# Moving the degree, scaled-adjacency and transition-transpose stages of a software-pipelined two-layer graph kernel by one iteration, and giving both adjacency transposes one PSUM bank

A Trainium2 kernel in raw Bass, reviewed for correctness before it was run.

## The reference

~~~python
import numpy as np
import jax
import jax.numpy as jnp
def _softmax(x, axis=-1):
    return jax.nn.softmax(x, axis=axis)
def _gelu(x):
    return jax.nn.gelu(x, approximate=True)
def _silu(x):
    return jax.nn.silu(x)
def _sigmoid(x):
    return jax.nn.sigmoid(x)
def _layernorm(x, axis=-1, eps=1e-05):
    m = jnp.mean(x, axis=axis, keepdims=True)
    v = jnp.var(x, axis=axis, keepdims=True)
    return (x - m) / jnp.sqrt(v + eps)
def _scatter_add(tgt, idx, src, axis=0):
    return tgt.at[idx].add(src)
def _segment_sum(src, seg, n):
    return jax.ops.segment_sum(src, seg, n)
kernel_name = 'mk_adj_resnorm_d2_adj_r2_fb0e44'
def setup_inputs(seed: int=0):
    np.random.seed(seed)
    _w = jnp.asarray
    def _rec_inputs():
        import jax
        import jax.numpy as jnp
        _gk = jax.random.key(seed)
        x = -0.0002928 + 1 * jax.random.normal(jax.random.fold_in(_gk, 1), (32, 256, 256), jnp.float32)
        _w = (1.0 + jnp.arange(256, dtype=jnp.float32)) ** (-0.5)
        _w = _w / _w.mean()
        _pij = jnp.clip(0.015625 * _w[:, None] * _w[None, :], 0.0, 1.0)
        _a = jax.random.uniform(jax.random.fold_in(_gk, 2), (32, 256, 256)) < _pij
        _a = jnp.logical_or(_a, jnp.swapaxes(_a, -1, -2))
        _a = jnp.logical_or(_a, jnp.eye(256, dtype=bool))
        _af = _a.astype(jnp.float32)
        _af = _af * jax.random.uniform(jax.random.fold_in(_gk, 3), (32, 256, 256), jnp.float32, 0.05, 1)
        adj = _af
        return (x, adj)
    x, adj = _rec_inputs()
    def _L0_gnn_setup():
        import jax, jax.numpy as jnp
        import numpy as np
        B, N, DIN, DOUT, K = (4, 1024, 256, 256, 3)
        key = jax.random.key(seed)
        ks = jax.random.split(key, 8)
        X = jax.random.normal(ks[0], (B, N, DIN), dtype=jnp.float32)
        A = jax.random.uniform(ks[1], (B, N, N), dtype=jnp.float32)
        Wv = jax.random.normal(ks[2], (DIN, DOUT), dtype=jnp.float32) * 0.02
        bv = jax.random.normal(ks[3], (DOUT,), dtype=jnp.float32) * 0.02
        aw = jax.random.normal(ks[4], (2 * DOUT, 1), dtype=jnp.float32) * 0.05
        ab = jax.random.normal(ks[5], (1,), dtype=jnp.float32) * 0.05
        Wk = jax.random.normal(ks[6], (K, DIN, DOUT), dtype=jnp.float32) * 0.02
        bk = jax.random.normal(ks[7], (K, DOUT), dtype=jnp.float32) * 0.02
        return {'X': X, 'A': A, 'Wv': Wv, 'bv': bv, 'aw': aw, 'ab': ab, 'Wk': Wk, 'bk': bk}
    _L0_gnn_all = _L0_gnn_setup()
    _L0_gnn_in = {k: v for k, v in _L0_gnn_all.items() if k in ('Wv', 'bv', 'aw', 'ab', 'Wk', 'bk')}
    del _L0_gnn_all
    def _L1_gnn_setup():
        import jax, jax.numpy as jnp
        import numpy as np
        EPS = 1e-06
        key = jax.random.key(seed)
        k1, k2, k3 = jax.random.split(key, 3)
        B, N, F, O = (8, 2048, 256, 256)
        x = jax.random.normal(k1, (B, N, F), dtype=jnp.float32)
        adj = jax.random.uniform(k2, (B, N, N), dtype=jnp.float32)
        W = jax.random.normal(k3, (O, 2 * F), dtype=jnp.float32) * (1.0 / np.sqrt(2 * F))
        return {'x': x, 'adj': adj, 'W': W}
    _L1_gnn_all = _L1_gnn_setup()
    _L1_gnn_in = {k: v for k, v in _L1_gnn_all.items() if k in ('W',)}
    del _L1_gnn_all
    return {'x': x, 'adj': adj, 'L0_gnn_Wv': _L0_gnn_in['Wv'], 'L0_gnn_bv': _L0_gnn_in['bv'], 'L0_gnn_aw': _L0_gnn_in['aw'], 'L0_gnn_ab': _L0_gnn_in['ab'], 'L0_gnn_Wk': _L0_gnn_in['Wk'], 'L0_gnn_bk': _L0_gnn_in['bk'], 'L1_gnn_W': _L1_gnn_in['W']}
def reference(x, adj, L0_gnn_Wv, L0_gnn_bv, L0_gnn_aw, L0_gnn_ab, L0_gnn_Wk, L0_gnn_bk, L1_gnn_W):
    import jax
    import jax.numpy as jnp
    def _L0_gnn_ref(X, A, Wv, bv, aw, ab, Wk, bk):
        import jax, jax.numpy as jnp
        import numpy as np
        B, N, DIN, DOUT, K = (4, 1024, 256, 256, 3)
        d = Wv.shape[1]
        Xw = X @ Wv + bv
        sj = Xw @ aw[:d, 0]
        si = Xw @ aw[d:, 0]
        e = jax.nn.leaky_relu(sj[:, None, :] + si[:, :, None] + ab[0], negative_slope=0.2)
        alpha_matrix = A * jnp.exp(e)
        transition = alpha_matrix / (jnp.sum(alpha_matrix, axis=-1, keepdims=True) + 1e-12)
        H = jnp.zeros(X.shape[:-1] + (d,), dtype=X.dtype)
        Xk = X
        for k in range(Wk.shape[0]):
            H = H + Xk @ Wk[k] + bk[k]
            Xk = jnp.einsum('bij,bjd->bid', transition, Xk)
        return jax.nn.relu(H)
    def _L1_gnn_ref(x, adj, W):
        import jax, jax.numpy as jnp
        import numpy as np
        EPS = 1e-06
        deg = jnp.sum(adj, axis=-1, keepdims=True)
        agg = jnp.einsum('bij,bjf->bif', adj, x) / jnp.maximum(deg, EPS)
        cat = jnp.concatenate([x, agg], axis=2)
        out = jnp.einsum('bnf,of->bno', cat, W)
        return jax.nn.relu(out)
    x = _layernorm(x + _L0_gnn_ref(x, adj, L0_gnn_Wv, L0_gnn_bv, L0_gnn_aw, L0_gnn_ab, L0_gnn_Wk, L0_gnn_bk), axis=-1)
    x = _layernorm(x + _L1_gnn_ref(x, adj, L1_gnn_W), axis=-1)
    return x
_drawn_inputs = setup_inputs
def setup_inputs(seed=0):
    import zlib
    import numpy as np
    out = dict(_drawn_inputs(seed))
    spreads = {}
    factors = {'L0_gnn_Wv': 3.249, 'L0_gnn_bv': 8.0, 'L0_gnn_aw': 3.373}
    for name, (base, spread) in spreads.items():
        noise = np.random.default_rng([zlib.crc32(name.encode()), seed]).standard_normal(out[name].shape)
        drawn = base * np.exp(spread * noise) if base else spread * noise
        out[name] = jnp.asarray(drawn.astype(out[name].dtype))
    for name, factor in factors.items():
        out[name] = (out[name] * factor).astype(out[name].dtype)
    return out
~~~

## The kernel before

This version passed the check below.

~~~python
import concourse.bass as bass
from concourse import mybir
from contextlib import ExitStack
def build(nc, x_in, adj_in, wv_in, bv_in, aw_in, ab_in, wk_in, bk_in, w1_in, out):
    f32, f32r = mybir.dt.float32, mybir.dt.float32r
    ALU, ACT, AX = mybir.AluOpType, mybir.ActivationFunctionType, mybir.AxisListType
    GRAPHS, N, D = x_in.shape
    P = 128
    NB = N // P
    DB = D // P
    LN_EPS, SUM_EPS, DEG_EPS, SLOPE = 1e-5, 1e-12, 1e-6, 0.2
    COLS = 4
    SJ, SI, SI_SLOPED = 0, 1, 2
    TILE = 32
    UNROLL = 2
    FIRST_LOOPED = 2
    LOOPED = (GRAPHS - 2 - FIRST_LOOPED) // UNROLL * UNROLL
    BEFORE = list(range(-2, FIRST_LOOPED))
    AFTER = list(range(FIRST_LOOPED + LOOPED, GRAPHS + 2))
    x_rows = x_in.rearrange("g (b p) d -> g p b d", p=P)
    x_tiles = x_in.rearrange("g (q a) (d c b) -> g c a d q b", a=TILE, b=TILE, c=P // TILE)
    adj_rows = adj_in.rearrange("g (b p) d -> g p b d", p=P)
    out_rows = out.rearrange("g (b p) d -> g p b d", p=P)
    def here(base, c):
        return not isinstance(base, int) or 0 <= c < GRAPHS
    def done(base, c):
        return base + (c + 1)
    def landed(base, c, transfers=1):
        return base * (8 * transfers) + 16 * transfers * (c // 2 + 1)
    ctx = ExitStack()
    with ctx:
        def sb(name, shape, dt=f32):
            return ctx.enter_context(nc.sbuf_tensor(name, shape, dt))
        def sem(name):
            return ctx.enter_context(nc.semaphore(name))
        x = sb("x", [P, 2, NB, D])
        xs = sb("xs", [P, 2, DB, N // TILE, TILE])
        xt = sb("xt", [P, DB, N])
        adj = sb("adj", [P, 2, NB, N])
        xt_hi, xt_lo = sb("xt_hi", [P, 2, DB, N], f32r), sb("xt_lo", [P, 2, DB, N], f32r)
        u_hi, u_lo = sb("u_hi", [P, 2, NB, D], f32r), sb("u_lo", [P, 2, NB, D], f32r)
        v_hi, v_lo = sb("v_hi", [P, NB, D], f32r), sb("v_lo", [P, NB, D], f32r)
        tt_hi, tt_lo = sb("tt_hi", [P, NB, N], f32r), sb("tt_lo", [P, NB, N], f32r)
        bt_hi, bt_lo = sb("bt_hi", [P, 2, NB, N], f32r), sb("bt_lo", [P, 2, NB, N], f32r)
        x1t_hi, x1t_lo = sb("x1t_hi", [P, DB, N], f32r), sb("x1t_lo", [P, DB, N], f32r)
        g_hi, g_lo = sb("g_hi", [P, NB, D], f32r), sb("g_lo", [P, NB, D], f32r)
        steep, gentle = sb("steep", [P, NB, N]), sb("gentle", [P, NB, N])
        trans = sb("trans", [P, NB, N])
        badj = sb("badj", [P, NB, N])
        y1 = sb("y1", [P, NB, D])
        x1 = sb("x1", [P, 2, NB, D])
        y2 = sb("y2", [P, NB, D])
        res = sb("res", [P, 2, NB, D])
        scores = sb("scores", [P, NB, COLS])
        row_sum, row_inv = sb("row_sum", [P, NB]), sb("row_inv", [P, NB])
        deg, deg_inv = sb("deg", [P, NB]), sb("deg_inv", [P, NB])
        deg_scratch = sb("deg_scratch", [P, NB, N])
        bn1, bn2 = sb("bn1", [P, NB, 6]), sb("bn2", [P, NB, 6])
        mv1, mv2 = sb("mv1", [P, NB, 2]), sb("mv2", [P, NB, 2])
        ln_var, ln_rstd, ln_shift = (sb(f"ln_{name}", [P, 2, NB]) for name in ("var", "rstd", "shift"))
        w2_hi, w2_lo = sb("w2_hi", [P, DB, D + COLS], f32r), sb("w2_lo", [P, DB, D + COLS], f32r)
        w10_hi, w10_lo = sb("w10_hi", [P, DB, 2 * D], f32r), sb("w10_lo", [P, DB, 2 * D], f32r)
        wax_hi, wax_lo = sb("wax_hi", [P, DB, 2 * D], f32r), sb("wax_lo", [P, DB, 2 * D], f32r)
        wk = sb("wk", [P, 3, DB, D])
        wv = sb("wv", [P, DB, D])
        wcat = sb("wcat", [P, D // P, 2 * D])
        aw = sb("aw", [P, 2, D])
        bv, ab, bk = sb("bv", [P, D]), sb("ab", [P, 1]), sb("bk", [P, 3, D])
        bias01, bias = sb("bias01", [P, D]), sb("bias", [P, D])
        w2s = sb("w2s", [P, DB, COLS])
        score_scratch = sb("score_scratch", [P, 6, D])
        const_parts, score_const = sb("const_parts", [P, 3]), sb("score_const", [P, COLS])
        minus_half, minus_one, ln_eps = sb("minus_half", [P, NB]), sb("minus_one", [P, NB]), sb("ln_eps", [P, NB])
        ident = sb("ident", [P, P])
        def bank(name, shape):
            return ctx.enter_context(nc.psum_tensor(name, shape, f32))
        u_ps = bank("u_ps", [P, 2, 512])
        vh_ps = bank("vh_ps", [P, 2, 512])
        go_ps = bank("go_ps", [P, 2, 512])
        ta_ps = bank("ta_ps", [P, 2, 256])
        tb_ps = bank("tb_ps", [P, 2, 256])
        sj_ps = u_ps[:, :, 384:512]
        v_ps, h_ps = vh_ps[:, :, 0:D], vh_ps[:, :, D:2 * D]
        g_ps, o_ps = go_ps[:, :, 0:D], go_ps[:, :, D:2 * D]
        s_x = [sem(f"s_x{i}") for i in range(2)]
        s_xs = [sem(f"s_xs{i}") for i in range(2)]
        s_adj = [sem(f"s_adj{i}") for i in range(2)]
        s_res = [sem(f"s_res{i}") for i in range(2)]
        s_wk = [sem(f"s_wk{i}") for i in range(3)]
        s_wcat, s_wv, s_const_in, s_bk = sem("s_wcat"), sem("s_wv"), sem("s_const_in"), sem("s_bk")
        s_ident0, s_ident, s_half = sem("s_ident0"), sem("s_ident"), sem("s_half")
        s_wt = sem("s_wt")
        s_whi, s_wlo = sem("s_whi"), sem("s_wlo")
        W2, W2_COLS, W1, W0, WX, WA = range(1, 7)
        s_cols, s_parts, s_const = sem("s_cols"), sem("s_parts"), sem("s_const")
        s_bias01, s_bias = sem("s_bias01"), sem("s_bias")
        p_u, p_sj, p_tt, p_bt = sem("p_u"), sem("p_sj"), sem("p_tt"), sem("p_bt")
        p_v, p_h, p_x1t, p_g, p_o = sem("p_v"), sem("p_h"), sem("p_x1t"), sem("p_g"), sem("p_o")
        a_xt, a_u, a_tt, a_bt = sem("a_xt"), sem("a_u"), sem("a_tt"), sem("a_bt")
        a_v, a_x1t, a_g, a_exp, a_deg = sem("a_v"), sem("a_x1t"), sem("a_g"), sem("a_exp"), sem("a_deg")
        v_xt = sem("v_xt")
        v_u, v_tt, v_bt = sem("v_u"), sem("v_tt"), sem("v_bt")
        v_v, v_x1t, v_g = sem("v_v"), sem("v_x1t"), sem("v_g")
        v_degc, v_deg = sem("v_degc"), sem("v_deg")
        v_alpha, v_sum, v_inv, v_exp = sem("v_alpha"), sem("v_sum"), sem("v_inv"), sem("v_exp")
        v_hb, v_y1, v_mv1 = sem("v_hb"), sem("v_y1"), sem("v_mv1")
        v_y2, v_mv2 = sem("v_y2"), sem("v_mv2")
        g_xt = sem("g_xt")
        g_t, g_badj, g_x1, g_res = sem("g_t"), sem("g_badj"), sem("g_x1"), sem("g_res")
        block = ctx.enter_context(nc.Block())
        @block.sync
        def _(sp):
            def load_x(base, c):
                if here(base, c):
                    if here(base, c - 2):
                        sp.wait_ge(v_y1, done(base, c - 2))
                    sp.dma_start(x[:, c % 2], x_rows[base + c]).then_inc(s_x[c % 2], 16)
            def load_tiles(base, c):
                if here(base, c):
                    if here(base, c - 2):
                        sp.wait_ge(v_xt, done(base, c - 2))
                    for t in range(P // TILE):
                        sp.dma_start(xs[t * TILE:(t + 1) * TILE, c % 2], x_tiles[base + c, t]).then_inc(s_xs[c % 2], 16)
            def load_adj(base, c):
                if not here(base, c):
                    return
                if here(base, c - 2):
                    sp.wait_ge(v_alpha, done(base, c - 2))
                    sp.wait_ge(g_badj, done(base, c - 2))
                sp.dma_start(adj[:, c % 2], adj_rows[base + c]).then_inc(s_adj[c % 2], 16)
            def store(base, c):
                if here(base, c):
                    sp.wait_ge(g_res, done(base, c))
                    sp.dma_start(out_rows[base + c], res[:, c % 2]).then_inc(s_res[c % 2], 16)
            def iteration(base, k):
                load_tiles(base, k + 2)
                load_adj(base, k + 2)
                load_x(base, k + 1)
                store(base, k - 2)
            def load_wk(i):
                sp.dma_start(wk[:, i], wk_in[i].rearrange("(b p) d -> p b d", p=P)).then_inc(s_wk[i], 16)
            load_tiles(0, 0)
            load_wk(2)
            load_adj(0, 0)
            load_tiles(0, 1)
            load_wk(1)
            sp.dma_start(wcat[:], w1_in.rearrange("(b p) f -> p b f", p=P)).then_inc(s_wcat, 16)
            load_wk(0)
            load_adj(0, 1)
            load_x(0, 0)
            for k in BEFORE[2:]:
                iteration(0, k)
            with sp.Fori(0, LOOPED // UNROLL) as group:
                for k in range(FIRST_LOOPED, FIRST_LOOPED + UNROLL):
                    iteration(group * UNROLL, k)
            for k in AFTER:
                iteration(0, k)
            for slot in range(2):
                sp.wait_ge(s_res[slot], landed(0, GRAPHS - 2 + slot))
        @block.gpsimd
        def _(gp):
            nc.gpsimd.memset(ident[:], 0.0).then_inc(s_ident0, 1)
            nc.gpsimd.memset(minus_half[:], -0.5).then_inc(s_half, 1)
            nc.gpsimd.memset(minus_one[:], -1.0).then_inc(s_half, 1)
            nc.gpsimd.memset(ln_eps[:], LN_EPS).then_inc(s_half, 1)
            gp.wait_ge(s_ident0, 1)
            nc.gpsimd.affine_select(out=ident[:], in_=ident[:], compare_op=ALU.not_equal, fill=1.0, base=0,
                                    pattern=[[-1, P]], channel_multiplier=1).then_inc(s_ident, 1)
            gp.wait_ge(s_half, 3)
            def normalise(layer, mv, src, dst, finished):
                nc.gpsimd.tensor_tensor(ln_var[:, layer], mv[:, :, 1], ln_eps[:], ALU.add)
                nc.gpsimd.tensor_tensor(ln_shift[:, layer], mv[:, :, 0], minus_one[:], ALU.mult)
                gp.drain()
                nc.gpsimd.tensor_tensor(ln_rstd[:, layer], ln_var[:, layer], minus_half[:], ALU.pow)
                gp.drain()
                nc.gpsimd.tensor_tensor(ln_shift[:, layer], ln_shift[:, layer], ln_rstd[:, layer], ALU.mult)
                gp.drain()
                for b in range(NB):
                    last = nc.gpsimd.tensor_scalar(dst[:, b], src[:, b], ln_rstd[:, layer, b:b + 1], ln_shift[:, layer, b:b + 1],
                                                   ALU.mult, ALU.add)
                last.then_inc(finished, 1)
            def split_xt(base, c):
                if here(base, c):
                    gp.wait_ge(a_xt, done(base, c))
                    nc.gpsimd.tensor_tensor(xt_lo[:, c % 2], xt[:], xt_hi[:, c % 2].bitcast(f32),
                                            ALU.subtract).then_inc(g_xt, 1)
            def iteration(base, k):
                if here(base, k + 1):
                    gp.wait_ge(v_deg, done(base, k + 1))
                    if here(base, k):
                        gp.wait_ge(p_bt, done(base, k))
                    nc.gpsimd.tensor_tensor(badj[:], adj[:, (k + 1) % 2],
                                            deg_inv[:, :, None].broadcast_to([P, NB, N]), ALU.mult).then_inc(g_badj, 1)
                if here(base, k - 2):
                    gp.wait_ge(v_mv2, done(base, k - 2))
                    if here(base, k - 4):
                        gp.wait_ge(s_res[k % 2], landed(base, k - 4))
                    normalise(1, mv2, y2[:], res[:, k % 2], g_res)
                if k > -1:
                    split_xt(base, k + 2)
                if here(base, k + 1):
                    gp.wait_ge(v_inv, done(base, k + 1))
                    nc.gpsimd.tensor_tensor(trans[:], trans[:], row_inv[:, :, None].broadcast_to([P, NB, N]),
                                            ALU.mult).then_inc(g_t, 1)
                if here(base, k):
                    gp.wait_ge(v_mv1, done(base, k))
                    normalise(0, mv1, y1[:], x1[:, k % 2], g_x1)
            split_xt(0, 0)
            split_xt(0, 1)
            for k in BEFORE[1:]:
                iteration(0, k)
            with gp.Fori(0, LOOPED // UNROLL) as group:
                for k in range(FIRST_LOOPED, FIRST_LOOPED + UNROLL):
                    iteration(group * UNROLL, k)
            for k in AFTER:
                iteration(0, k)
        @block.scalar
        def _(act):
            def high(dst, src, finished):
                nc.scalar.activation(dst, src, ACT.Copy).then_inc(finished, 1)
            act.dma_start(wv[:], wv_in.rearrange("(b p) d -> p b d", p=P)).then_inc(s_wv, 16)
            act.dma_start(aw[:], aw_in.rearrange("(h d) one -> one h d", d=D).broadcast_to([P, 2, D])).then_inc(s_wv, 16)
            act.dma_start(bv[:], bv_in.rearrange("(one d) -> one d", one=1).broadcast_to([P, D])).then_inc(s_const_in, 16)
            act.dma_start(ab[:], ab_in.rearrange("(one d) -> one d", one=1).broadcast_to([P, 1])).then_inc(s_const_in, 16)
            act.dma_start(bk[:], bk_in.rearrange("(one k) d -> one k d", one=1).broadcast_to([P, 3, D])).then_inc(s_bk, 16)
            def exponentials(base, c):
                act.wait_ge(p_sj, done(base, c))
                for b in range(NB):
                    nc.scalar.activation(steep[:, b].rearrange("p (j q) -> p j q", q=P), sj_ps, ACT.Exp,
                                         bias=scores[:, b, SI:SI + 1])
                    last = nc.scalar.activation(gentle[:, b].rearrange("p (j q) -> p j q", q=P), sj_ps, ACT.Exp,
                                                bias=scores[:, b, SI_SLOPED:SI_SLOPED + 1], scale=SLOPE)
                last.then_inc(a_exp, 1)
            def degrees(base, c):
                if here(base, c):
                    act.wait_ge(s_adj[c % 2], landed(base, c))
                    for b in range(NB):
                        last = nc.scalar.activation(deg_scratch[:, b], adj[:, c % 2, b], ACT.Copy,
                                                    accum_out=deg[:, b:b + 1])
                    last.then_inc(a_deg, 1)
            def high_xt(base, c):
                if here(base, c):
                    act.wait_ge(v_xt, done(base, c))
                    high(xt_hi[:, c % 2], xt[:], a_xt)
            def high_u(base, c):
                if here(base, c):
                    act.wait_ge(p_u, done(base, c))
                    high(u_hi[:, c % 2], u_ps[:, :, 0:D], a_u)
            def iteration(base, k):
                if here(base, k):
                    act.wait_ge(p_tt, done(base, k))
                    high(tt_hi[:], tb_ps[:], a_tt)
                    high(bt_hi[:, k % 2], ta_ps[:], a_bt)
                if k != 0:
                    high_u(base, k + 1)
                else:
                    exponentials(base, 1)
                if here(base, k - 1):
                    act.wait_ge(p_x1t, done(base, k - 1))
                    high(x1t_hi[:], ta_ps[:], a_x1t)
                if here(base, k):
                    act.wait_ge(p_v, done(base, k))
                    high(v_hi[:], v_ps, a_v)
                if here(base, k + 1) and k != 0:
                    exponentials(base, k + 1)
                high_xt(base, k + 2)
                if here(base, k - 1):
                    act.wait_ge(p_g, done(base, k - 1))
                    high(g_hi[:], g_ps, a_g)
                degrees(base, k + 2)
            act.wait_ge(s_wk[2], 16)
            high(w2_hi[:, :, 0:D], wk[:, 2], s_whi)
            high_xt(0, 0)
            act.wait_ge(s_cols, 1)
            high(w2_hi[:, :, D:D + COLS], w2s[:], s_whi)
            degrees(0, 0)
            act.wait_ge(s_wk[1], 16)
            high(w10_hi[:, :, 0:D], wk[:, 1], s_whi)
            act.wait_ge(g_xt, done(0, 0))
            high_xt(0, 1)
            high_u(0, 0)
            exponentials(0, 0)
            act.wait_ge(s_wk[0], 16)
            high(w10_hi[:, :, D:2 * D], wk[:, 0], s_whi)
            act.wait_ge(s_wt, 1)
            high(wax_hi[:, :, D:2 * D], v_ps, s_whi)
            high(wax_hi[:, :, 0:D], h_ps, s_whi)
            high_u(0, 1)
            act.wait_ge(v_deg, done(0, 0))
            degrees(0, 1)
            for k in BEFORE[2:]:
                iteration(0, k)
            with act.Fori(0, LOOPED // UNROLL) as group:
                for k in range(FIRST_LOOPED, FIRST_LOOPED + UNROLL):
                    iteration(group * UNROLL, k)
            for k in AFTER:
                iteration(0, k)
        @block.vector
        def _(dve):
            def low(dst, src, hi, finished):
                nc.vector.tensor_tensor(dst, src, hi.bitcast(f32), ALU.subtract).then_inc(finished, 1)
            nc.vector.memset(w2s[:], 0.0).then_inc(s_parts, 1)
            nc.vector.memset(score_const[:], 0.0).then_inc(s_parts, 1)
            dve.wait_ge(s_parts, 2)
            dve.wait_ge(s_wv, 16 * 2)
            for b in range(DB):
                for col in (SJ, SI):
                    nc.vector.scalar_tensor_tensor(score_scratch[:, 2 * b + col], wv[:, b], 1.0, aw[:, col], ALU.mult,
                                                   ALU.mult, accum_out=w2s[:, b, col:col + 1]).then_inc(s_parts, 1)
            dve.wait_ge(s_parts, 2 + 4)
            nc.vector.tensor_scalar(w2s[:, :, SI_SLOPED], w2s[:, :, SI], SLOPE, None, ALU.mult).then_inc(s_cols, 1)
            def score_constant():
                dve.wait_ge(s_const_in, 16 * 2)
                for col in (SJ, SI):
                    nc.vector.scalar_tensor_tensor(score_scratch[:, 4 + col], bv[:], 1.0, aw[:, col], ALU.mult,
                                                   ALU.mult, accum_out=const_parts[:, col:col + 1]).then_inc(s_parts, 1)
                dve.wait_ge(s_parts, 2 + 6)
                nc.vector.scalar_tensor_tensor(score_const[:, SI:SI + 1], const_parts[:, 0:1], ab[:],
                                               const_parts[:, 1:2], ALU.add, ALU.add).then_inc(s_const, 1)
                dve.wait_ge(s_const, 1)
                nc.vector.tensor_scalar(score_const[:, SI_SLOPED:SI_SLOPED + 1], score_const[:, SI:SI + 1], SLOPE,
                                        None, ALU.mult).then_inc(s_const, 1)
                dve.wait_ge(s_const, 2)
            def summed_biases():
                dve.wait_ge(s_bk, 16)
                nc.vector.tensor_tensor(bias01[:], bk[:, 0], bk[:, 1], ALU.add).then_inc(s_bias01, 1)
                dve.wait_ge(s_bias01, 1)
                nc.vector.tensor_tensor(bias[:], bias01[:], bk[:, 2], ALU.add).then_inc(s_bias, 1)
                dve.wait_ge(s_bias, 1)
            def degrees(base, c):
                if here(base, c):
                    if here(base, c - 1):
                        dve.wait_ge(g_badj, done(base, c - 1))
                    dve.wait_ge(a_deg, done(base, c))
                    nc.vector.tensor_scalar(deg_inv[:], deg[:], DEG_EPS, None, ALU.max).then_inc(v_degc, 1)
                    dve.wait_ge(v_degc, done(base, c))
                    nc.vector.reciprocal(deg_inv[:], deg_inv[:]).then_inc(v_deg, 1)
            def split_u(base, c):
                if here(base, c):
                    dve.wait_ge(a_u, done(base, c))
                    nc.vector.tensor_tensor(scores[:], u_ps[:, :, D:D + COLS],
                                            score_const[:, None, :].broadcast_to([P, NB, COLS]), ALU.add)
                    low(u_lo[:, c % 2], u_ps[:, :, 0:D], u_hi[:, c % 2], v_u)
            def transpose_x(base, c):
                if here(base, c):
                    if here(base, c - 1):
                        dve.wait_ge(g_xt, done(base, c - 1))
                    dve.wait_ge(s_xs[c % 2], landed(base, c, P // TILE))
                    nc.vector.transpose(xt[:].rearrange("p d n -> p (d n)"),
                                        xs[:, c % 2].rearrange("p d q b -> p (d q b)")).then_inc(v_xt, 1)
            def edge_weights(base, c):
                if here(base, c):
                    dve.wait_ge(a_exp, done(base, c))
                    nc.vector.tensor_tensor(steep[:], steep[:], gentle[:], ALU.max).then_inc(v_exp, 1)
                    dve.wait_ge(v_exp, done(base, c))
                    for b in range(NB):
                        last = nc.vector.scalar_tensor_tensor(trans[:, b], adj[:, c % 2, b], 1.0, steep[:, b],
                                                              ALU.mult, ALU.mult, accum_out=row_sum[:, b:b + 1])
                    last.then_inc(v_alpha, 1)
            def row_inverse(base, c):
                if here(base, c):
                    dve.wait_ge(v_alpha, done(base, c))
                    nc.vector.tensor_scalar(row_inv[:], row_sum[:], SUM_EPS, None, ALU.add).then_inc(v_sum, 1)
                    dve.wait_ge(v_sum, done(base, c))
                    nc.vector.reciprocal(row_inv[:], row_inv[:]).then_inc(v_inv, 1)
            def statistics(base, c, y, written, bn, mv, finished):
                dve.wait_ge(written, done(base, c))
                for b in range(NB):
                    nc.vector.bn_stats(bn[:, b], y[:, b])
                dve.drain()
                for b in range(NB):
                    last = nc.vector.bn_aggr(mv[:, b], bn[:, b])
                last.then_inc(finished, 1)
            def iteration(base, k):
                degrees(base, k + 1)
                if here(base, k):
                    dve.wait_ge(a_tt, done(base, k))
                    low(tt_lo[:], tb_ps[:], tt_hi[:], v_tt)
                    dve.wait_ge(a_bt, done(base, k))
                    low(bt_lo[:, k % 2], ta_ps[:], bt_hi[:, k % 2], v_bt)
                if here(base, k - 2):
                    dve.wait_ge(p_o, done(base, k - 2))
                    if here(base, k - 3):
                        dve.wait_ge(g_res, done(base, k - 3))
                    nc.vector.scalar_tensor_tensor(y2[:], o_ps, 0.0, x1[:, (k - 2) % 2], ALU.max,
                                                   ALU.add).then_inc(v_y2, 1)
                    statistics(base, k - 2, y2[:], v_y2, bn2[:], mv2[:], v_mv2)
                if k != 0:
                    split_u(base, k + 1)
                else:
                    edge_weights(base, 1)
                if here(base, k - 1):
                    dve.wait_ge(a_x1t, done(base, k - 1))
                    low(x1t_lo[:], ta_ps[:], x1t_hi[:], v_x1t)
                if here(base, k):
                    dve.wait_ge(a_v, done(base, k))
                    low(v_lo[:], v_ps, v_hi[:], v_v)
                transpose_x(base, k + 2)
                if k != 0:
                    edge_weights(base, k + 1)
                if here(base, k - 1):
                    dve.wait_ge(a_g, done(base, k - 1))
                    low(g_lo[:], g_ps, g_hi[:], v_g)
                row_inverse(base, k + 1)
                if here(base, k):
                    dve.wait_ge(p_h, done(base, k))
                    nc.vector.tensor_tensor(y1[:], h_ps, bias[:, None, :].broadcast_to([P, NB, D]),
                                            ALU.add).then_inc(v_hb, 1)
                    dve.wait_ge(v_hb, done(base, k))
                    dve.wait_ge(s_x[k % 2], landed(base, k))
                    nc.vector.scalar_tensor_tensor(y1[:], y1[:], 0.0, x[:, k % 2], ALU.max,
                                                   ALU.add).then_inc(v_y1, 1)
                    statistics(base, k, y1[:], v_y1, bn1[:], mv1[:], v_mv1)
            transpose_x(0, 0)
            dve.wait_ge(s_whi, W2)
            low(w2_lo[:, :, 0:D], wk[:, 2], w2_hi[:, :, 0:D], s_wlo)
            dve.wait_ge(s_whi, W2_COLS)
            low(w2_lo[:, :, D:D + COLS], w2s[:], w2_hi[:, :, D:D + COLS], s_wlo)
            score_constant()
            degrees(0, 0)
            dve.wait_ge(s_whi, W1)
            low(w10_lo[:, :, 0:D], wk[:, 1], w10_hi[:, :, 0:D], s_wlo)
            transpose_x(0, 1)
            split_u(0, 0)
            edge_weights(0, 0)
            row_inverse(0, 0)
            dve.wait_ge(s_whi, W0)
            low(w10_lo[:, :, D:2 * D], wk[:, 0], w10_hi[:, :, D:2 * D], s_wlo)
            dve.wait_ge(s_whi, WA)
            low(wax_lo[:, :, D:2 * D], v_ps, wax_hi[:, :, D:2 * D], s_wlo)
            low(wax_lo[:, :, 0:D], h_ps, wax_hi[:, :, 0:D], s_wlo)
            split_u(0, 1)
            summed_biases()
            for k in BEFORE[2:]:
                iteration(0, k)
            with dve.Fori(0, LOOPED // UNROLL) as group:
                for k in range(FIRST_LOOPED, FIRST_LOOPED + UNROLL):
                    iteration(group * UNROLL, k)
            for k in AFTER:
                iteration(0, k)
        @block.tensor
        def _(pe):
            def product(dst, left, right, b, first):
                left_hi, left_lo = left
                right_hi, right_lo = right
                rows = slice(b * P, (b + 1) * P)
                for lh, rh in ((left_hi, right_lo), (left_lo, right_hi), (left_hi, right_hi)):
                    for kb in range(2):
                        last = nc.tensor.matmul(dst, lh[:, kb, rows], rh[:, kb], start=first, stop=True,
                                                skip_group_check=True)
                        first = False
                return last
            def transposed(dst, src):
                for c in range(2):
                    for r in range(2):
                        last = nc.tensor.transpose(dst[:, c, r * P:(r + 1) * P], src[:, r, c * P:(c + 1) * P],
                                                   ident[:])
                return last
            def u_product(base, c):
                if here(base, c):
                    pe.wait_ge(g_xt, done(base, c))
                    if here(base, c - 1):
                        pe.wait_ge(a_exp, done(base, c - 1))
                    for b in range(NB):
                        last = product(u_ps[:, b, 0:D + COLS], (xt_hi[:, c % 2], xt_lo[:, c % 2]), (w2_hi, w2_lo), b,
                                       True)
                    last.then_inc(p_u, 1)
            def broadcast_sj(base, c):
                if here(base, c):
                    pe.wait_ge(v_u, done(base, c))
                    for b in range(NB):
                        last = nc.tensor.transpose(sj_ps[:, b], scores[:, b, SJ:SJ + 1].broadcast_to([P, P]), ident[:])
                    last.then_inc(p_sj, 1)
            def transpose_b(base, c):
                if here(base, c):
                    pe.wait_ge(g_badj, done(base, c))
                    transposed(ta_ps, badj).then_inc(p_bt, 1)
            def transpose_t(base, c):
                if here(base, c):
                    pe.wait_ge(g_t, done(base, c))
                    transposed(tb_ps, trans).then_inc(p_tt, 1)
            def iteration(base, k):
                if here(base, k):
                    if here(base, k - 1):
                        pe.wait_ge(v_hb, done(base, k - 1))
                    for b in range(NB):
                        product(vh_ps[:, b], (xt_hi[:, k % 2], xt_lo[:, k % 2]), (w10_hi, w10_lo), b, True)
                if k != 0:
                    u_product(base, k + 1)
                else:
                    broadcast_sj(base, 1)
                if here(base, k - 1):
                    pe.wait_ge(g_x1, done(base, k - 1))
                    if here(base, k):
                        pe.wait_ge(v_bt, done(base, k))
                    transposed(ta_ps, x1[:, (k - 1) % 2]).then_inc(p_x1t, 1)
                if here(base, k):
                    pe.wait_ge(v_tt, done(base, k))
                    for b in range(NB):
                        last = product(v_ps[:, b], (tt_hi, tt_lo), (u_hi[:, k % 2], u_lo[:, k % 2]), b, False)
                    last.then_inc(p_v, 1)
                if k != 0:
                    broadcast_sj(base, k + 1)
                if here(base, k - 1):
                    if here(base, k - 2):
                        pe.wait_ge(v_y2, done(base, k - 2))
                    pe.wait_ge(v_x1t, done(base, k - 1))
                    for b in range(NB):
                        last = product(go_ps[:, b], (x1t_hi, x1t_lo), (wax_hi, wax_lo), b, True)
                    last.then_inc(p_g, 1)
                if here(base, k):
                    pe.wait_ge(v_v, done(base, k))
                    for b in range(NB):
                        last = product(h_ps[:, b], (tt_hi, tt_lo), (v_hi, v_lo), b, False)
                    last.then_inc(p_h, 1)
                transpose_b(base, k + 1)
                if here(base, k - 1):
                    pe.wait_ge(v_g, done(base, k - 1))
                    for b in range(NB):
                        last = product(o_ps[:, b], (bt_hi[:, (k - 1) % 2], bt_lo[:, (k - 1) % 2]), (g_hi, g_lo), b,
                                       False)
                    last.then_inc(p_o, 1)
                transpose_t(base, k + 1)
            pe.wait_ge(s_ident, 1)
            pe.wait_ge(s_wlo, W2_COLS)
            u_product(0, 0)
            pe.wait_ge(s_wcat, 16)
            transposed(v_ps, wcat[:, :, 0:D])
            transposed(h_ps, wcat[:, :, D:2 * D]).then_inc(s_wt, 1)
            broadcast_sj(0, 0)
            transpose_b(0, 0)
            u_product(0, 1)
            transpose_t(0, 0)
            pe.wait_ge(s_wlo, WA)
            for k in BEFORE[2:]:
                iteration(0, k)
            with pe.Fori(0, LOOPED // UNROLL) as group:
                for k in range(FIRST_LOOPED, FIRST_LOOPED + UNROLL):
                    iteration(group * UNROLL, k)
            for k in AFTER:
                iteration(0, k)
_INS = ["x", "adj", "L0_gnn_Wv", "L0_gnn_bv", "L0_gnn_aw", "L0_gnn_ab", "L0_gnn_Wk", "L0_gnn_bk", "L1_gnn_W"]
def kernel(**inputs):
    import numpy as np
    import concourse.bacc as bacc
    from concourse.bass_utils import run_bass_kernel_spmd
    nc = bacc.Bacc("TRN2", target_bir_lowering=False, num_devices=1)
    arrays, args = {}, []
    for name in _INS:
        a = np.ascontiguousarray(inputs[name])
        arrays[f"in_{name}"] = a
        args.append(nc.dram_tensor(f"in_{name}", a.shape, mybir.dt.from_np(a.dtype), kind="ExternalInput").ap())
    out = nc.dram_tensor("result", arrays["in_x"].shape, mybir.dt.float32, kind="ExternalOutput").ap()
    build(nc, *args, out)
    r = run_bass_kernel_spmd(nc, [arrays], core_ids=[0])
    return r.results[0]["result"]
~~~

## The change

The change runs `deg_inv`, the scaling by `deg_inv` and the transpose of the second layer's adjacency path in the iteration of their own graph instead of one iteration ahead; ACT's row sums move from two iterations ahead to one. The transition transpose is slotted between the two halves of the `vh_ps` product. Both adjacency transposes now go through `tb_ps`, so `ta_ps` serves only the `x1` transposes and its `v_bt` handshake is dropped. On the vector engine, the layer-2 residual and the tile transpose of `x` move earlier, so that less work queues behind the transition matrix.

~~~diff
--- before.py
+++ after.py
@@ -184,13 +184,13 @@
                     gp.wait_ge(a_xt, done(base, c))
                     nc.gpsimd.tensor_tensor(xt_lo[:, c % 2], xt[:], xt_hi[:, c % 2].bitcast(f32),
                                             ALU.subtract).then_inc(g_xt, 1)
             def iteration(base, k):
-                if here(base, k + 1):
-                    gp.wait_ge(v_deg, done(base, k + 1))
-                    if here(base, k):
-                        gp.wait_ge(p_bt, done(base, k))
-                    nc.gpsimd.tensor_tensor(badj[:], adj[:, (k + 1) % 2],
+                if here(base, k):
+                    gp.wait_ge(v_deg, done(base, k))
+                    if here(base, k - 1):
+                        gp.wait_ge(p_bt, done(base, k - 1))
+                    nc.gpsimd.tensor_tensor(badj[:], adj[:, k % 2],
                                             deg_inv[:, :, None].broadcast_to([P, NB, N]), ALU.mult).then_inc(g_badj, 1)
                 if here(base, k - 2):
                     gp.wait_ge(v_mv2, done(base, k - 2))
                     if here(base, k - 4):
@@ -249,9 +249,8 @@
             def iteration(base, k):
                 if here(base, k):
                     act.wait_ge(p_tt, done(base, k))
                     high(tt_hi[:], tb_ps[:], a_tt)
-                    high(bt_hi[:, k % 2], ta_ps[:], a_bt)
                 if k != 0:
                     high_u(base, k + 1)
                 else:
                     exponentials(base, 1)
@@ -260,15 +259,17 @@
                     high(x1t_hi[:], ta_ps[:], a_x1t)
                 if here(base, k):
                     act.wait_ge(p_v, done(base, k))
                     high(v_hi[:], v_ps, a_v)
+                    act.wait_ge(p_bt, done(base, k))
+                    high(bt_hi[:, k % 2], tb_ps[:], a_bt)
                 if here(base, k + 1) and k != 0:
                     exponentials(base, k + 1)
                 high_xt(base, k + 2)
                 if here(base, k - 1):
                     act.wait_ge(p_g, done(base, k - 1))
                     high(g_hi[:], g_ps, a_g)
-                degrees(base, k + 2)
+                degrees(base, k + 1)
             act.wait_ge(s_wk[2], 16)
             high(w2_hi[:, :, 0:D], wk[:, 2], s_whi)
             high_xt(0, 0)
             act.wait_ge(s_cols, 1)
@@ -285,10 +286,8 @@
             act.wait_ge(s_wt, 1)
             high(wax_hi[:, :, D:2 * D], v_ps, s_whi)
             high(wax_hi[:, :, 0:D], h_ps, s_whi)
             high_u(0, 1)
-            act.wait_ge(v_deg, done(0, 0))
-            degrees(0, 1)
             for k in BEFORE[2:]:
                 iteration(0, k)
             with act.Fori(0, LOOPED // UNROLL) as group:
                 for k in range(FIRST_LOOPED, FIRST_LOOPED + UNROLL):
@@ -371,21 +370,20 @@
                 for b in range(NB):
                     last = nc.vector.bn_aggr(mv[:, b], bn[:, b])
                 last.then_inc(finished, 1)
             def iteration(base, k):
-                degrees(base, k + 1)
-                if here(base, k):
-                    dve.wait_ge(a_tt, done(base, k))
-                    low(tt_lo[:], tb_ps[:], tt_hi[:], v_tt)
-                    dve.wait_ge(a_bt, done(base, k))
-                    low(bt_lo[:, k % 2], ta_ps[:], bt_hi[:, k % 2], v_bt)
+                degrees(base, k)
                 if here(base, k - 2):
                     dve.wait_ge(p_o, done(base, k - 2))
                     if here(base, k - 3):
                         dve.wait_ge(g_res, done(base, k - 3))
                     nc.vector.scalar_tensor_tensor(y2[:], o_ps, 0.0, x1[:, (k - 2) % 2], ALU.max,
                                                    ALU.add).then_inc(v_y2, 1)
                     statistics(base, k - 2, y2[:], v_y2, bn2[:], mv2[:], v_mv2)
+                if here(base, k):
+                    dve.wait_ge(a_tt, done(base, k))
+                    low(tt_lo[:], tb_ps[:], tt_hi[:], v_tt)
+                transpose_x(base, k + 2)
                 if k != 0:
                     split_u(base, k + 1)
                 else:
                     edge_weights(base, 1)
@@ -394,9 +392,10 @@
                     low(x1t_lo[:], ta_ps[:], x1t_hi[:], v_x1t)
                 if here(base, k):
                     dve.wait_ge(a_v, done(base, k))
                     low(v_lo[:], v_ps, v_hi[:], v_v)
-                transpose_x(base, k + 2)
+                    dve.wait_ge(a_bt, done(base, k))
+                    low(bt_lo[:, k % 2], tb_ps[:], bt_hi[:, k % 2], v_bt)
                 if k != 0:
                     edge_weights(base, k + 1)
                 if here(base, k - 1):
                     dve.wait_ge(a_g, done(base, k - 1))
@@ -416,9 +415,8 @@
             low(w2_lo[:, :, 0:D], wk[:, 2], w2_hi[:, :, 0:D], s_wlo)
             dve.wait_ge(s_whi, W2_COLS)
             low(w2_lo[:, :, D:D + COLS], w2s[:], w2_hi[:, :, D:D + COLS], s_wlo)
             score_constant()
-            degrees(0, 0)
             dve.wait_ge(s_whi, W1)
             low(w10_lo[:, :, 0:D], wk[:, 1], w10_hi[:, :, 0:D], s_wlo)
             transpose_x(0, 1)
             split_u(0, 0)
@@ -473,35 +471,38 @@
                     last.then_inc(p_sj, 1)
             def transpose_b(base, c):
                 if here(base, c):
                     pe.wait_ge(g_badj, done(base, c))
-                    transposed(ta_ps, badj).then_inc(p_bt, 1)
+                    transposed(tb_ps, badj).then_inc(p_bt, 1)
             def transpose_t(base, c):
                 if here(base, c):
                     pe.wait_ge(g_t, done(base, c))
+                    if here(base, c - 1):
+                        pe.wait_ge(v_bt, done(base, c - 1))
                     transposed(tb_ps, trans).then_inc(p_tt, 1)
             def iteration(base, k):
                 if here(base, k):
                     if here(base, k - 1):
                         pe.wait_ge(v_hb, done(base, k - 1))
                     for b in range(NB):
                         product(vh_ps[:, b], (xt_hi[:, k % 2], xt_lo[:, k % 2]), (w10_hi, w10_lo), b, True)
+                        if b == 0:
+                            transpose_t(base, k)
                 if k != 0:
                     u_product(base, k + 1)
                 else:
                     broadcast_sj(base, 1)
                 if here(base, k - 1):
                     pe.wait_ge(g_x1, done(base, k - 1))
-                    if here(base, k):
-                        pe.wait_ge(v_bt, done(base, k))
                     transposed(ta_ps, x1[:, (k - 1) % 2]).then_inc(p_x1t, 1)
                 if here(base, k):
                     pe.wait_ge(v_tt, done(base, k))
                     for b in range(NB):
                         last = product(v_ps[:, b], (tt_hi, tt_lo), (u_hi[:, k % 2], u_lo[:, k % 2]), b, False)
                     last.then_inc(p_v, 1)
                 if k != 0:
                     broadcast_sj(base, k + 1)
+                transpose_b(base, k)
                 if here(base, k - 1):
                     if here(base, k - 2):
                         pe.wait_ge(v_y2, done(base, k - 2))
                     pe.wait_ge(v_x1t, done(base, k - 1))
@@ -512,26 +513,22 @@
                     pe.wait_ge(v_v, done(base, k))
                     for b in range(NB):
                         last = product(h_ps[:, b], (tt_hi, tt_lo), (v_hi, v_lo), b, False)
                     last.then_inc(p_h, 1)
-                transpose_b(base, k + 1)
                 if here(base, k - 1):
                     pe.wait_ge(v_g, done(base, k - 1))
                     for b in range(NB):
                         last = product(o_ps[:, b], (bt_hi[:, (k - 1) % 2], bt_lo[:, (k - 1) % 2]), (g_hi, g_lo), b,
                                        False)
                     last.then_inc(p_o, 1)
-                transpose_t(base, k + 1)
             pe.wait_ge(s_ident, 1)
             pe.wait_ge(s_wlo, W2_COLS)
             u_product(0, 0)
             pe.wait_ge(s_wcat, 16)
             transposed(v_ps, wcat[:, :, 0:D])
             transposed(h_ps, wcat[:, :, D:2 * D]).then_inc(s_wt, 1)
             broadcast_sj(0, 0)
-            transpose_b(0, 0)
             u_product(0, 1)
-            transpose_t(0, 0)
             pe.wait_ge(s_wlo, WA)
             for k in BEFORE[2:]:
                 iteration(0, k)
             with pe.Fori(0, LOOPED // UNROLL) as group:
~~~

## The check

The check is the build for the chip, then a run in the instruction-level simulator with its race detector on. The run must end, and the outputs must be finite and agree with the reference within bounds. The ways it can end:

A. it passes
B. a data race: two accesses to the same memory (SBUF, PSUM or DRAM) that nothing orders, a PSUM bank conflict among them
C. a semaphore race: a wait that different increments can meet, or an increment or clear that is not ordered with a wait and can change what the wait sees
D. deadlock or hang: instructions wait on each other for ever, whether the build finds the cycle, the simulator stops, or the run times out
E. NaN or inf turns up in an output or on the way
F. wrong values: finite, but they differ from the reference by more than the check allows
G. a read of memory that was never written or still holds another tile's data, or an access out of bounds
H. the build refuses the kernel: no space, an operand or instruction that the hardware rules do not allow, or a check of the builder such as low-precision accumulation
I. the chip stops the program with an error

## The review, before the run

Here k is the iteration, with 32 graphs and `done(base, c)` = c + 1.

**PSUM**
- `tb_ps` is safe. `transpose_t(k)` now waits `pe.wait_ge(v_bt, done(base, c - 1))`. `v_bt` follows `a_bt`, so both readers of the previous B transpose are finished. `transpose_b(k)` comes after `pe.wait_ge(v_tt, done(base, k))` in the same iteration, and `v_tt` follows `a_tt`.
- `ta_ps` is safe. The `x1` transpose in iteration k overwrites graph k-2's result. PE already waited for `v_x1t` of k-2 before the `go_ps` product in iteration k-1.
- `vh_ps` is safe. The transpose between b = 0 and b = 1 lands in another bank, so no accumulation bits are disturbed.

**SBUF reuse**
- `badj`: rewritten after `p_bt` of k-1. Safe.
- `deg_inv`: rewritten after `g_badj` of k-1. Safe.
- `deg`: ACT's `degrees(base, k + 1)` follows its wait on `p_bt` of k. That implies `g_badj`, then `v_deg` of k, so the old `deg` has been read. The removed prelude wait on `v_deg` is not missed.
- `trans`: `edge_weights(k+1)` follows DVE's wait on `a_tt` of k, hence `p_tt`. Safe.
- `bt_hi`/`bt_lo`: the next `transpose_t` waits `v_bt` before the `o_ps` product. At k = 32 that transpose is absent, but `v_g` comes from a later DVE instruction than `bt_lo`. Reuse two graphs later is behind `p_bt`, after the old product in PE order.
- `tt_hi`/`tt_lo`: rewritten after `p_tt` of k, which PE issues after the `h_ps` product of k-1. Safe.
- `xt`: `transpose_x(k+2)` still waits `g_xt` of k+1. Safe.

**Deadlock**
- PE emits p_tt, p_u, p_x1t, p_v, p_sj, p_bt, p_g, p_h, p_o. ACT waits for p_bt before p_sj, but PE's waits ahead of `transpose_b` need nothing that ACT issues after that wait, and `transpose_b` itself waits only for `g_badj` of k. That needs `v_deg` of k, at the start of DVE's iteration.
- SP's `load_adj(k+2)` waits for `g_badj` of k, which needs no `adj` later than that of k. No cycle appears in the steady state, at k = 0 or in the tail.

**`adj`, the place that deserves the least trust**
- The overwrite side is covered: `load_adj(k+2)` waits for `v_alpha` and `g_badj` of k, and the latter implies ACT's degree read.
- The load side is not. `s_adj` is waited on in one place only, ACT's `degrees`: `act.wait_ge(s_adj[c % 2], landed(base, c))`.
- `edge_weights(c)` reads `adj[:, c % 2, b]` on DVE after waiting only for `a_exp` and `v_exp`.
- Before the change, DVE ran `degrees(base, k + 1)` at the top of iteration k. Its wait on `a_deg` >= k+2 proved that `adj` of k+1 had landed.
- Now DVE runs `degrees(base, k)`, with `a_deg` >= k+1, which proves only graph k. `edge_weights(base, k + 1)` still runs in iteration k.
- `a_exp` does not help. ACT runs `exponentials(k+1)` before `degrees(base, k + 1)` in the same iteration, so it has not yet waited for that transfer.
- Graph 0 is covered: ACT's prelude runs `degrees(0, 0)` before `exponentials(0, 0)`.
- Graph 1 is the first failure. The prelude's `degrees(0, 1)` is gone, and iteration 0's `edge_weights(base, 1)` has only `a_exp` >= 2 and `a_deg` >= 1 behind it. Nothing there follows `s_adj[1]` >= 16.
- `transpose_x(2)` waits for tiles queued later by SP, but a later transfer's completion does not order an earlier one (the Trainium skill, "DMA: Bandwidth & Descriptors"). At graph 31 even that later tile load is absent.

The DMA write of `adj` and the DVE read are therefore unordered for graphs 1 to 31. The load is issued well ahead, so the simulated values are probably correct. A detector that works from ordering reports the race anyway.

Shapes, dtypes and arithmetic are unchanged.

A 7%, B 86%, C 1%, D 2%, E 1%, F 1%, G 1%, H 1%, I 0%.

Forecast: B

## The result

The version failed with a data race.

~~~text
RaceCondition: Single-core race (core 0)
READ(adj) without proper synchronization with prior op WRITE(adj) that updates s_adj1 to 256, but this READ only waited on s_adj1 >= 240. The prior op is SDMA packets on HWDGE queue of SP (qSPDynamicHW) engines 0,1,2,3,4,5,6,7,8,9,10,11,12,13,14,15 (#220 on engine 0).
Prior Instruction I-162 :  SP DMACopy wait:S[g_badj]>=R[SP_tmp_96] out=[dt.float32@adj_set+512:[[1024, 128], [256, 2], [1, 256]], R64[SP_bcreg0_lo:SP_bcreg0_hi]] in=[dt.float32@in_adj_set:R[SP_tmp_142][[256, 128], [32768, 2], [1, 256]], R64[SP_bcreg0_lo:SP_bcreg0_hi]] queue=qSPDynamicHW mode=Copy oob_is_err=True cce_op=AluOpType.bypass single_packet=False ant_dge_precooked=True  update:S[s_adj1]+=16
Current Instruction I-847 : DVE TensorScalarPtr wait:S[v_exp]>=32 out=[dt.float32@trans_set:[[512, 128], [1, 256]], dt.float32@row_sum_set:[[2, 128], [1, 1]]] in=[dt.float32@adj_set+512:[[1024, 128], [1, 256]], 1, dt.float32@steep_set:[[512, 128], [1, 256]]] op0=AluOpType.mult reverse0=False op1=AluOpType.mult reverse1=False apply_transpose=False is_tensor_scalar_addr=False is_scalar_tensor_tensor=True is_tensor_tensor_scan=False negate_second_output=False 
Prior Instruction Traceback:
  File 
~~~

## The repair

A later version passed the same check. Against the failing version:

~~~diff
--- before.py
+++ after.py
@@ -352,6 +352,7 @@
                     dve.wait_ge(a_exp, done(base, c))
                     nc.vector.tensor_tensor(steep[:], steep[:], gentle[:], ALU.max).then_inc(v_exp, 1)
                     dve.wait_ge(v_exp, done(base, c))
+                    dve.wait_ge(s_adj[c % 2], landed(base, c))
                     for b in range(NB):
                         last = nc.vector.scalar_tensor_tensor(trans[:, b], adj[:, c % 2, b], 1.0, steep[:, b],
                                                               ALU.mult, ALU.mult, accum_out=row_sum[:, b:b + 1])
~~~

## Why

The fault is a lost ordering between the load of `adj` and its read on the vector engine. In the failing version `s_adj` is waited on in one place only, the scalar engine's `degrees`: `act.wait_ge(s_adj[c % 2], landed(base, c))`. GpSimd's `badj` product depends on that wait through `a_deg` and `v_deg`. `edge_weights(c)` reads `adj[:, c % 2, b]` after its own waits, which are on `a_exp` and `v_exp` alone.

Before the change, the vector engine opened iteration k with `degrees(base, k + 1)`. Its wait on `a_deg` >= k+2 proved that graph k+1 had landed before `edge_weights(base, k + 1)` later in that iteration. The change makes the opening call `degrees(base, k)`, which proves graph k only. On the scalar engine `degrees(base, k + 1)` now comes after `exponentials(base, k + 1)`. So `a_exp` for graph k+1 says nothing about that graph's adjacency either.

The message fits graph 31.
- With 32 graphs, `LOOPED` is 28 and `AFTER` is 30 to 33. The literal wait `S[v_exp]>=32` is `done(0, 31)`, so the read is `edge_weights(0, 31)` in iteration 30.
- `adj_set+512` is slot 1, and `landed(0, 31)` is 16 × 16 = 256, the value that the load produces.
- The ordering that the vector engine does hold reaches only graph 29 in that slot: `landed(0, 29)` = 16 × 15 = 240. The report says "only waited on s_adj1 >= 240".
- The load is SP's `load_adj(base, k + 2)` in the last loop trip (base 26, k = 3, graph 31).

Graphs 1 to 30 have the same missing wait, yet the printed report names 31. One explanation fits. In iteration k, `transpose_x(base, k + 2)` precedes `edge_weights(k+1)` and waits on `s_xs` for tile loads that SP issues after `adj` of k+1. Each tile load has 32 partitions, which by the Trainium skill's "DMA: Bandwidth & Descriptors" gives 16 engines. That page also says a semaphore increment lands only after every earlier write from its own engine. The full tile count therefore implies that the earlier load has landed. In iteration 30 there is no graph 32, so `transpose_x` does nothing and that accidental cover ends. That the detector credits this chain is an inference from which graph it named; the printed text does not state it.

The repair is one line in `edge_weights`: `dve.wait_ge(s_adj[c % 2], landed(base, c))`, placed before the loop that reads `adj`. It waits on the completion of the very transfer being read, in every prelude, loop and tail instance. Nothing can push the count ahead, because the next load into the slot waits for `v_alpha` of this graph. It is a cure, not a silencing, since the read now cannot start before the data lands. It adds no cycle: the load of c itself waits for `v_alpha` and `g_badj` of c-2, nothing queued before it on SP waits for a later graph than c-2, and the repaired version passed. The diff has no other line, so the bank sharing and the reordering were left as they were.

The evidence does not show whether the values for graph 31 were wrong in the failing run.

## On a chip

The fault is real on a chip for graph 31. If its load were late, the vector engine would build `trans` and `row_sum` from graph 29's bytes left in slot 1 and give wrong output with no error; this rests on the code and on the DMA page's rule that only the full semaphore count means the data has landed. How often the load would be late is not shown; SP issues it an iteration earlier, so the harm may be rare.

## The review in hindsight

The review forecast the right letter and the right pair of accesses. The deciding step was to list every wait on `s_adj`, find only one, and then ask what `edge_weights(base, k + 1)` still had behind it once `degrees` moved from k+1 to k. It also checked that `a_exp` could not stand in, from the order of the calls on the scalar engine.

It has one real flaw. It wrote "Graph 1 is the first failure" and set aside the tile wait with "a later transfer's completion does not order an earlier one". The skill page is narrower. It says that a later transfer on fewer engines proves nothing about the others, while each increment follows all earlier writes of its own engine. Counting engines for the 32-partition tile load gives 16, so by that page its full count covers the earlier `adj` load for graphs 1 to 30.

The review did add "At graph 31 even that later tile load is absent", and graph 31 is the one the tool named. The claim "unordered for graphs 1 to 31" was therefore too wide, though the letter did not depend on it.

## What to carry to other kernels

When a stage moves to another iteration, list the readers that relied on its wait without having one of their own, and check what each still waits on for the buffer it reads. Give each engine that reads a DMA destination a wait on that transfer's own semaphore, or write down the chain that replaces it. Trace the last graphs separately: a later load that happens to order an earlier one may not exist there.
